# A change to a kernel

A Trainium2 kernel in raw Bass. Each change is traced through the code before it is run; then its result is given, and at the end why.

## The inputs

The reference program's inputs, by name, type and shape:

~~~text
x: float32 [12500, 64]
src: int32 [400000]
dst: int32 [400000]
edge_attr_32: float32 [400000, 32]
L0_gnn_u: float32 [16, 32]
L0_gnn_W1: float32 [192, 64]
L0_gnn_b1: float32 [64]
L0_gnn_W2: float32 [160, 64]
L0_gnn_b2: float32 [64]
L1_gnn_W1: float32 [64, 64]
L1_gnn_b1: float32 [64]
L1_gnn_We1: float32 [32, 64]
L1_gnn_be1: float32 [64]
L1_gnn_bias1: float32 [64]
L1_gnn_W2: float32 [64, 64]
L1_gnn_b2: float32 [64]
L1_gnn_We2: float32 [32, 64]
L1_gnn_be2: float32 [64]
L1_gnn_bias2: float32 [64]
L1_gnn_g1: float32 [64]
L1_gnn_beta1: float32 [64]
L1_gnn_g2: float32 [64]
L1_gnn_beta2: float32 [64]
~~~

## The kernel

This version passes the check below. Parts that the changes do not touch are left out, as marked.

~~~python
import concourse.bass as bass
from concourse import mybir
from contextlib import ExitStack
N, E, P, F, C, G = 12500, 400000, 128, 64, 32, 32
TILES = E // P
S = 5
STEPS = TILES // S
RING = 4
HEAD = 1 + RING
ITERS = (STEPS - HEAD) // RING
assert STEPS == HEAD + ITERS * RING
USES = [len(range(u, STEPS, RING)) for u in range(RING)]
NB = -(-N // P)
NPAD = NB * P
GB = 7
NG = NB // GB
GW = GB * F
REST = N - (NB - 1) * P
PARTS = 3
WIN = PARTS * F // 2
STACK = 3
SPAN = NPAD + P
W0 = F + C
CAT = F + C + 2
ROWS = 125
PER = TILES // ROWS
SCRATCH = 3 * PER * P
EPS = 1e-5
def build(nc, a, out):
    fp32, i32, bf16 = mybir.dt.float32, mybir.dt.int32, mybir.dt.bfloat16
    ALU, ACT, AX = mybir.AluOpType, mybir.ActivationFunctionType, mybir.AxisListType
    ctx = ExitStack()
    with ctx:
        def sb(name, shape, dt=fp32):
            return ctx.enter_context(nc.sbuf_tensor(name, shape, dt))
        def ps(name, shape):
            return ctx.enter_context(nc.psum_tensor(name, shape, fp32))
        def sem(name):
            return ctx.enter_context(nc.semaphore(name))
        def dram(name, shape, dt=fp32):
            return nc.dram_tensor(name, shape, dt).ap()
        source_table = [dram(f"source_table{l}", (NPAD, F)) for l in range(3)]
# ... lines 43 to 47 left out
        along = sb("along", [P, P])
        tri = sb("tri", [P, P])
        ident = sb("ident", [P, P])
        before = sb("before", [P, P])
# ... lines 52 to 68 left out
        first = sb("first", [P, NB + 1])
# ... lines 70 to 100 left out
        tile_rows = xflat[:, 0:2 * GB * P].bitcast(i32).rearrange("p (h q e) -> p h q e", h=2, e=P)
        is_less = xflat[:, 2 * GB * P:3 * GB * P].rearrange("p (q e) -> p q e", e=P)
        xt = sb("xt", [F, 2, GB * P])
        b_rows = sb("b_rows", [P, 2, GB, F])
        index = sb("index", [P, RING, S], i32)
        rows = sb("rows", [P, RING, S, F])
        at = 0
        def part(n, parts=P):
            nonlocal at
            at += n
            return scratch[0:parts, at - n:at]
        eat = part(RING * 2 * P, STACK * C).rearrange("p (u n e) -> p u n e", u=RING, n=2)
# ... lines 113 to 116 left out
        hit = sb("hit", [P, 2, S, P])
        summed_in = sb("summed_in", [P, 2, S, F])
        message = sb("message", [P, RING, S, W0])
        node_idx = sb("node_idx", [P, 2, GB], i32)
        fetched = sb("fetched", [P, 2, GB, W0])
        cat = sb("cat", [P, 2, GB, CAT])
        window_b = window.rearrange("p u s w -> p (u s w)").bitcast(bf16)\
            .rearrange("p (u s w) -> p u s w", u=RING, s=S)
        terms_b = by_rank[:, 0:NB * WIN].bitcast(bf16).rearrange("p (b w) -> p b w", b=NB)
        def within(of, at, n, parts=P):
            return of[:, :, :, :].rearrange("p u s w -> p (u s w)")[0:parts, at:at + n]
        cat_t = sb("cat_t", [CAT, 2, GB * P])
# ... lines 129 to 136 left out
        pre_ps = ps("pre_ps", [P, 2, 512])
        sum_ps = ps("sum_ps", [P, 4, 512])
        turn_ps = sum_ps[:, 2:4, :]
        out_ps = ps("out_ps", [P, 512])
        stat_ps = ps("stat_ps", [P, 512])
        turn = turn_ps.rearrange("p h n -> p (h n)")
        stage = [of[:, 0:GB * W0].rearrange("p (q w) -> p q w", w=W0) for of in
                 (rows.rearrange("p u s f -> p (u s f)"), hit.rearrange("p h s e -> p (h s e)"))]
        pre_wide = pre_ps[:, :, :].rearrange("p h n -> p (h n)")
        weights_in = sem("weights_in")
        firsts_in = sem("firsts_in")
        dst_in = sem("dst_in")
        xt_in = [sem(f"xt_in{h}") for h in range(2)]
        xn_in = sem("xn_in")
        tile_rows_in = [sem(f"tile_rows_in{h}") for h in range(2)]
        b_out = [sem(f"b_out{h}") for h in range(2)]
# ... lines 153 to 181 left out
        places_kept = sem("places_kept")
        cleared = sem("cleared")
        slot = range(RING)
        index_in = {u: sem(f"index_in_{u}") for u in (0, 2)}
        rows_in = [[sem(f"rows_in{l}_{u}") for u in slot] for l in range(3)]
        eat_in = {u: sem(f"eat_in_{u}") for u in (0, 2)}
        ea_in = [sem(f"ea_in_{u}") for u in slot]
        window_in = [sem(f"window_in_{u}") for u in slot]
        place_row_in = [sem(f"place_row_in_{u}") for u in slot]
# ... lines 191 to 193 left out
        pre_done = sem("pre_done")
        added = sem("added")
        message_made = sem("message_made")
# ... lines 197 to 200 left out
        tile_summed = [sem(f"tile_summed{l}") for l in range(3)]
        tile_added = [sem(f"tile_added{l}") for l in range(3)]
# ... lines 203 to 229 left out
        class Count:
            def __init__(self, engine, own):
                self.engine, self.own, self.base, self.n = engine, own, 0, 0
            def note(self, ins):
                ins.then_inc(self.own, 1)
                self.n += 1
            def wait(self):
                self.engine.wait_ge(self.own, self.base + self.n)
            def link(self, ins):
                self.note(ins)
                self.wait()
        def loop(engine, times, body, count=None, per=None):
            start = count.n if count else 0
            body(0, True)
# ... lines 244 to 252 left out
                count.base, count.n = 0, begin + times * per
        class Step:
            def __init__(self, i, j):
                self.i, self.j = i, j
                self.number, self.slot, self.turn = i * RING + j, j % RING, i + j // RING
                self.half = j % 2
                self.pair = self.slot - self.half
            def __add__(self, d):
                return Step(self.i, self.j + d)
            @property
            def opens_pair(self):
                return self.half == 0
            @property
            def both(self):
                return 1 if isinstance(self.number, int) and self.number == STEPS - 1 else 2
            @property
            def real(self):
                return not isinstance(self.number, int) or 0 <= self.number < STEPS
            def loads(self, l, each=16):
                return (self.turn + l * USES[self.slot]) * each + each
            def pair_loads(self, l=0):
                return (self.turn + l * USES[self.pair]) * 16 + 16
        def pipeline(engine, body, lead=0, lag=0):
            for n in range(-lead, HEAD):
                body(Step(0, n))
            tail = -(-lead // RING) or 1
            with engine.Fori(1, ITERS + 1 - tail) as i:
                for j in range(1, RING + 1):
                    body(Step(i, j))
            for n in range(STEPS - tail * RING, STEPS + lag):
                body(Step(0, n))
        def wait(engine, on, value):
            if not isinstance(value, int) or value > 0:
                engine.wait_ge(on, value)
        def column(table, k):
            return table[:, bass.ds(k, 1)]
        def over(row, shape, axis):
            return row.unsqueeze(axis).to_broadcast(shape)
        block = ctx.enter_context(nc.Block())
        def wait_for_table(engine, l):
            if l == 0:
                engine.wait_ge(b_out[1], 16 * NG // 2)
            else:
                engine.wait_ge(table_out[l - 1], 16 * (NG, NG // 2)[l - 1])
        def store_b(sp, g):
            sp.dma_start(source_table[0][g * GB * P:(g + 1) * GB * P, :].rearrange("(b p) f -> p b f", p=P),
                         b_rows[:, g % 2, :, :]).then_inc(b_out[g % 2], 16)
        def turned(g):
            to = (turn, pre_wide)[g % 2]
            return to[:, 0:GB * P].rearrange("p (q w) -> p q w", w=P)
        @block.sync
        def _(sp):
            rank_regs = [ctx.enter_context(sp.register(f"rank{s}")) for s in range(S)]
            sp.dma_start(tile_firsts[:, :], a["first_steps"].rearrange("(q c) -> q c", c=PER)).then_inc(firsts_in, 16)
            loads = [
                (w_ab[:, 0:F], a["L0_gnn_W1"][0:F, :]), (w_ab[:, F:2 * F], a["L0_gnn_W1"][F:2 * F, :]),
                *((w_edge[n * C:(n + 1) * C, n * F:(n + 1) * F], a["L0_gnn_W1"][2 * F:2 * F + C, :]) for n in range(STACK)),
# ... lines 310 to 326 left out
            for to, of in loads:
                sp.dma_start(to, of).then_inc(weights_in, 16)
            assert len(loads) == N_WEIGHTS
            sp.dma_start(dst_i, a["dst_steps"].rearrange("(q c) e -> q (c e)", c=PER)).then_inc(dst_in, 16)
            sp.dma_start(tile_behind[:, :], a["behind_steps"].rearrange("(q c) -> q c", c=PER)).then_inc(dst_in, 16)
            for g in range(NG):
                h = g % 2
                if g >= 2:
                    sp.wait_ge(ab_done, g - 1)
                sp.dma_start(xt[:, h, :], a["x_t"][:, g * GB * P:(g + 1) * GB * P]).then_inc(xt_in[h], 16)
                if g >= 1:
                    sp.wait_ge(ab_kept, g)
                    store_b(sp, g - 1)
            sp.wait_ge(ab_kept, NG)
            store_b(sp, NG - 1)
            def load_index(m):
                sp.dma_start(index[:, m.slot:m.slot + m.both, :], a["src_steps"][bass.ds(m.number, m.both), :, :]
                             .rearrange("k p s -> p k s")).then_inc(index_in[m.slot], 16)
            for n in range(0, RING, 2):
                load_index(Step(0, n))
            sp.wait_ge(places_b_made, 1)
            sp.dma_start(place_rows.rearrange("(q c) e -> q (c e)", c=PER), places_b).then_inc(places_out, 16)
# ... lines 349 to 360 left out
            for h in range(2):
                sp.wait_ge(b_out[h], 16 * NG // 2)
            for l in range(3):
                if l:
                    wait_for_table(sp, l)
                def steps(at, l=l):
                    m = at + 6
                    early = l == 0 and isinstance(m.number, int) and m.number < RING
                    if m.real and m.opens_pair and not early:
                        for u in range(2):
                            wait(sp, rows_in[l][m.slot + u], m.turn * (16 * S))
                        load_index(m)
                    m = at + 5
                    if l == 0 and m.real:
                        wait(sp, pre_done, m.number - RING + 1)
                        sp.reg_load(rank_regs, tile_ranks[:, bass.ds(m.number * S, S)])
                        for s in range(S):
                            r = sp.snap(rank_regs[s], min_val=0, max_val=NPAD)
                            sp.dma_start(window[:, m.slot, s, :], ranked[bass.ds(r, P), :])\
                                .then_inc(window_in[m.slot], 16)
                        wait(sp, spread_made, m.number - RING + 1)
                        sp.dma_start(place_row[:, m.slot, :], place_rows[bass.ds(m.number * S, S), :]
                                     .rearrange("s e -> (s e)").partition_broadcast(P))\
                            .then_inc(place_row_in[m.slot], 16)
                    m = at + 4
                    if l == 0 and m.real and m.opens_pair:
                        wait(sp, pre_done, m.number - RING + 2)
                        sp.dma_start(eat[:, m.slot:m.slot + m.both, :, :],
                                     a["edge_t_steps"][bass.ds(m.number, m.both), :, :, :]
                                     .rearrange("k c n e -> c k n e")).then_inc(eat_in[m.slot], 16)
                    if l == 1 and m.real:
                        wait(sp, tile_summed[l], (m.number - RING + 1) * S)
                        sp.dma_start(message[:, m.slot, :, F:W0], a["edge_steps"][bass.ds(m.number, 1), :, :, :]
                                     .rearrange("k p s c -> (k p) s c")).then_inc(ea_in[m.slot], 16)
                pipeline(sp, steps, lead=6)
                for g in range(NG):
                    sp.wait_ge(rank_kept[l], g + 1)
                    sp.dma_start(sums[l][g * GB * P:(g + 1) * GB * P, :].rearrange("(b p) w -> p b w", p=P),
# ... lines 399 to 426 left out
        def _(pool):
            for m in (tri, ident, before, shift, wrap, ones):
                nc.gpsimd.memset(m[:, :], 0.0 if m in (ident, shift, wrap) else 1.0).then_inc(pool_step, 1)
            nc.gpsimd.memset(unreal[:, :], -1.0).then_inc(pool_step, 1)
            exact = dict(allow_small_or_imprecise_dtypes=True)
            nc.gpsimd.iota(along[:, :], pattern=[[1, P]], base=0, channel_multiplier=0, **exact).then_inc(consts, 1)
            nc.gpsimd.iota(node[:, :], pattern=[[P, NB]], base=0, channel_multiplier=1, **exact).then_inc(consts, 1)
            nc.gpsimd.iota(lane[:, :], pattern=[[1, 1]], base=0, channel_multiplier=1, **exact).then_inc(consts, 1)
            pool.wait_ge(pool_step, 7)
            for m, op, fill, base, ch, st in ((tri, ALU.is_ge, 0.0, 0, 1, -1), (ident, ALU.not_equal, 1.0, 0, 1, -1),
                                              (before, ALU.is_ge, 0.0, -1, -1, 1), (shift, ALU.not_equal, 1.0, -1, 1, -1),
                                              (wrap, ALU.not_equal, 1.0, P - 1, 1, -1),
                                              (unreal, ALU.is_ge, 0.0, -REST, 1, 0)):
                nc.gpsimd.affine_select(out=m[:, :], in_=m[:, :], compare_op=op, fill=fill, base=base,
                                        pattern=[[st, P]], channel_multiplier=ch).then_inc(consts, 1)
            pool.wait_ge(tile_known, 1)
            dst_rows = a["dst_rows"]
            for g in range(NG):
                if g >= 2:
                    pool.wait_ge(rows_compared, g - 1)
                for q in range(GB):
                    b = g * GB + q
                    nc.gpsimd.indirect_dma_start(
                        tile_rows[:, g % 2, q, :], None, dst_rows[:, :],
                        bass.IndirectOffsetOnAxis(ap=tile_of[:, b:b + 1], axis=0)).then_inc(tile_rows_in[g % 2], 16)
            pool.wait_ge(place_known, 1)
            pool.wait_ge(ab_kept, NG)
            pool.wait_ge(term_low, NG)
            for b in range(NB):
                nc.gpsimd.indirect_dma_start(
                    ranked[:, :], bass.IndirectOffsetOnAxis(ap=place[:, b:b + 1], axis=0),
                    terms[:, b, :], None).then_inc(ranked_out, 16)
            for h in range(2):
                pool.wait_ge(b_out[h], 16 * NG // 2)
            for l in range(3):
                def steps(at, l=l):
                    wait(pool, added if l == 0 else tile_summed[l],
                         (at.number - RING + 1) * (1 if l == 0 else S))
                    pool.wait_ge(index_in[at.pair], at.pair_loads(l))
                    pool.nop(nofuse=True)
                    for s in range(S):
                        to = message[:, at.slot, s, 0:F] if l == 1 else rows[:, at.slot, s, :]
                        nc.gpsimd.indirect_dma_start(
                            to, None, source_table[l][:, :],
                            bass.IndirectOffsetOnAxis(ap=index[:, at.slot, s:s + 1], axis=0))\
                            .then_inc(rows_in[l][at.slot], 16)
                pipeline(pool, steps)
                for g in range(NG):
                    h = g % 2
                    if g >= 2:
                        pool.wait_ge(cat_made[l], g - 1)
                    nc.gpsimd.tensor_copy(node_idx[:, h, :], rank_i[:, g * GB:(g + 1) * GB]).then_inc(idx_copied[l], 1)
                    pool.wait_ge(idx_copied[l], g + 1)
                    pool.wait_ge(sums_out[l][h], 16 * (g // 2 + 1))
                    pool.nop(nofuse=True)
                    for q in range(GB):
                        nc.gpsimd.indirect_dma_start(
                            fetched[:, h, q, 0:width[l]], None, sums[l][0:(g + 1) * GB * P, :],
                            bass.IndirectOffsetOnAxis(ap=node_idx[:, h, q:q + 1], axis=0))\
                            .then_inc(fetched_in[l][h], 16)
        @block.tensor
        def _(pe):
# ... lines 489 to 495 left out
            mm(stat_ps[:, 128:128 + NB], before[:, :], t[0][:, :], start=True, stop=True)
            mm(stat_ps[:, 256:256 + NB], ones[:, :], t[0][:, :], start=True, stop=True).then_inc(prefixed, 1)
            pe.wait_ge(weights_in, 16 * N_WEIGHTS)
            pe.wait_ge(globals_ready, 1)
# ... lines 500 to 512 left out
            mm(stat_ps[:, 0:NB], shift[:, :], first[:, 0:NB], start=True, stop=False)
            mm(stat_ps[:, 0:NB], wrap[:, :], first[:, 1:NB + 1], start=False, stop=True).then_inc(last_ps, 1)
            pe.wait_ge(some_known, 1)
            mm(stat_ps[:, 128:128 + NB], before[:, :], some[:, :], start=True, stop=True)
            mm(stat_ps[:, 256:256 + NB], ones[:, :], some[:, :], start=True, stop=True).then_inc(rank_ps, 1)
            pe.wait_ge(moves_known, 1)
            mm(out_ps[0:ROWS, 0:1], tri[0:ROWS, 0:ROWS], moves_upto[:, PER - 1:PER], start=True, stop=True)\
# ... lines 520 to 526 left out
                nc.tensor.transpose(turn_ps[:, c % 2, 0:ROWS], starts[:, c * P:(c + 1) * P], ident[0:ROWS, 0:ROWS])\
                    .then_inc(places_turned, 1)
            def before_relu(m):
                pe.wait_ge(eat_in[m.pair], m.pair_loads())
                wait(pe, added, m.number - 1)
                pe.wait_ge(spread_made, m.number + 1)
                pe.wait_ge(window_in[m.slot], m.loads(0, 16 * S))
                for q in range(0, S, STACK):
                    n = min(STACK, S - q)
                    mm(pre_ps[:, m.half, q * F:(q + n) * F], eat[0:n * C, m.slot, q // STACK, :],
                       w_edge[0:n * C, 0:n * F], start=True, stop=False)
                    for s in range(q, q + n):
                        for c in range(PARTS):
                            one = mm(pre_ps[:, m.half, s * F:(s + 1) * F], spread[:, m.half, s, :],
                                     window_b[:, m.slot, s, c * F:(c + 1) * F], start=False,
                                     stop=(c == PARTS - 1 and s == q + n - 1))
                one.then_inc(pre_done, 1)
            for l in range(3):
                w = width[l]
                def steps(at, l=l, w=w):
                    if l == 0 and (at + 2).real:
                        before_relu(at + 2)
                    if not at.real:
                        return
                    if l == 0:
                        pe.wait_ge(message_made, at.number + 1)
                    else:
                        pe.wait_ge(rows_in[l][at.slot], at.loads(0, 16 * S))
                        if l == 1:
                            pe.wait_ge(ea_in[at.slot], at.loads(0))
                    pe.wait_ge(hit_made[l], at.number + 1)
                    for s in range(S):
                        wait(pe, tile_added[l], at.number * S + (s - 3))
                        mm(sum_ps[0:w, (at.j * S + s) % 4, 0:P], (message if l < 2 else rows)[:, at.slot, s, 0:w],
                           hit[:, at.half, s, :], start=True, stop=True).then_inc(tile_summed[l], 1)
                pipeline(pe, steps, lead=2 if l == 0 else 0)
                pe.wait_ge(tile_added[l], TILES)
                for g in range(NG):
                    if g >= 2:
# ... lines 566 to 596 left out
                def column_sums(g, l, opens=False):
                    pe.wait_ge(node_kept[l], g + 1)
                    mm(stat_ps[:, 0:GW], ones[:, :], conv[:, bass.ds(g * GB, GB), :].rearrange("p q f -> p (q f)"),
                       start=opens, stop=False)
                loop(pe, NG // 2, groups)
                if l:
# ... lines 603 to 606 left out
                    def square_sums(i, peeled, l=l):
                        for h in range(2):
                            pe.wait_ge(squared[l], i * 2 + h + 1)
                            mm(stat_ps[:, 0:GW], ones[:, :], z[:, h, :, :].rearrange("p q f -> p (q f)"),
                               start=(peeled and h == 0), stop=False).then_inc(square_used[l], 1)
                    loop(pe, NG // 2, square_sums)
                    mm(stat_ps[:, (GB - 1) * F:GW], unreal[:, :], z[:, 1, GB - 1, :], start=False, stop=True)\
                        .then_inc(stat_done, 1)
        @block.scalar
        def _(act):
            copy = nc.scalar.copy
            for g in range(NG):
                h = g % 2
                of = (turn, pre_wide)[h][:, 0:GB * P].rearrange("p (q w) -> p q w", w=P)
                act.wait_ge(ab_done, g + 1)
                if g >= 2:
                    act.wait_ge(term_low, g - 1)
                copy(y[:, h, :, :], of[:, :, 0:F])
                copy(terms_b[:, g * GB:(g + 1) * GB, 0:F], of[:, :, 0:F]).then_inc(term_high, 1)
                if g >= 2:
                    act.wait_ge(b_out[h], 16 * (g // 2))
                copy(b_rows[:, h, :, :], of[:, :, F:P]).then_inc(ab_kept, 1)
                act.wait_ge(term_rest, g + 1)
                copy(terms_b[:, g * GB:(g + 1) * GB, F:2 * F], y[:, h, :, :]).then_inc(term_mid, 1)
            for l in range(3):
                w = width[l]
                def steps(at):
                    act.wait_ge(added, at.number + 1)
                    wait(act, tile_summed[0], (at.number - RING + 1) * S)
                    nc.scalar.activation(message[:, at.slot, :, 0:F], summed_in[:, at.half, :, :], ACT.Relu)\
                        .then_inc(message_made, 1)
                if l == 0:
                    pipeline(act, steps)
                for g in range(NG):
                    act.wait_ge(rank_turned[l], g + 1)
                    if g >= 2:
                        act.wait_ge(sums_out[l][g % 2], 16 * (g // 2))
                    copy(stage[g % 2][:, :, 0:w], turned(g)[:, :, 0:w]).then_inc(rank_kept[l], 1)
                def groups(i, peeled, l=l):
                    for h in range(2):
                        g = i * 2 + h
                        act.wait_ge(cat_turned[l], g + 1)
                        if not peeled:
                            act.wait_ge(node_out[l], i * 2 + h - 1)
                        copy(cat_t[:, h, :], turn[0:CAT, 0:GB * P]).then_inc(cat_t_made[l], 1)
                        if l == 0 and not (peeled and h == 0):
                            root(g - 1)
                def root(g):
                    act.wait_ge(var_made, g + 1)
                    nc.scalar.activation(m7[:, 3, :], m7[:, 2, :], ACT.Sqrt, bias=eps[:, :], scale=1.0 / F)\
                        .then_inc(dev_made, 1)
# ... lines 658 to 660 left out
                if l:
                    def squares(i, peeled, l=l):
                        for h in range(2):
                            g = i * 2 + h
                            act.wait_ge(centred[l], g + 1)
                            if not peeled:
                                act.wait_ge(square_used[l], i * 2 + h - 1)
                            nc.scalar.activation(z[:, h, :, :], conv[:, bass.ds(g * GB, GB), :], ACT.Square)\
                                .then_inc(squared[l], 1)
                    loop(act, NG // 2, squares)
                    act.wait_ge(bn_var_made, l)
                    nc.scalar.activation(dev[:, :], var[:, :], ACT.Sqrt, bias=eps[:, :], scale=1.0 / N)\
                        .then_inc(bn_dev_made, 1)
            def last_roots(i, peeled):
                act.wait_ge(last_var_made, i + 1)
                nc.scalar.activation(m14[:, 3, :], m14[:, 2, :], ACT.Sqrt, bias=eps[:, :], scale=1.0 / F)\
                    .then_inc(last_dev_made, 1)
            loop(act, NG // 2, last_roots)
        @block.vector
        def _(dve):
            V = nc.vector
            count = Count(dve, dve_step)
            link = count.link
            def after_norm(src, centre, result, m, n, var_sem, dev_sem, done, g):
                wide = [P, n, F]
                link(V.tensor_reduce(m[:, 0, :], src, AX.X, ALU.add))
                link(V.tensor_scalar(m[:, 1, :], m[:, 0, :], 1.0 / F, None, ALU.mult))
                link(V.tensor_tensor(centre, src, over(m[:, 1, :], wide, 2), ALU.subtract))
                link(V.tensor_tensor(src, centre, centre, ALU.mult))
                V.tensor_reduce(m[:, 2, :], src, AX.X, ALU.add).then_inc(var_sem, 1)
                dve.wait_ge(dev_sem, g + 1)
                link(V.reciprocal(m[:, 4, :], m[:, 3, :]))
                V.tensor_tensor(result, centre, over(m[:, 4, :], wide, 2), ALU.mult).then_inc(done, 1)
            def prefix():
                link(V.tensor_copy(t[1][:, :], stat_ps[:, 256:256 + NB]))
                link(V.tensor_tensor_scan(t[2][:, :], ones[:, 0:NB], t[1][:, :], 0.0, ALU.mult, ALU.add))
                link(V.tensor_tensor(t[3][:, :], t[2][:, :], t[1][:, :], ALU.subtract))
                link(V.tensor_tensor(t[3][:, :], t[3][:, :], stat_ps[:, 128:128 + NB], ALU.add))
# ... lines 699 to 736 left out
            def compare(i, peeled):
                for h in range(2):
# ... lines 739 to 748 left out
                    link(V.tensor_tensor(is_less, tile_rows[:, h, :, :],
                                         over(node[:, bass.ds(g * GB, GB)], [P, GB, P], 2), ALU.is_lt))
                    V.tensor_reduce(t[5][:, bass.ds(g * GB, GB)], is_less, AX.X, ALU.add).then_inc(rows_compared, 1)
            loop(dve, NG // 2, compare, count)
            dve.wait_ge(rows_compared, NG)
# ... lines 754 to 765 left out
            link(V.tensor_tensor(t[5][:, :], t[5][:, :], some[:, :], ALU.mult))
            V.tensor_tensor(place[:, :], t[5][:, :], t[4][:, :], ALU.add).then_inc(place_known, 1)
            dve.wait_ge(row_moves_ps, 1)
            link(V.tensor_copy(row_moves[:, :], out_ps[0:ROWS, 0:1]))
# ... lines 770 to 776 left out
            for l in range(3):
# ... lines 778 to 780 left out
                    dve.wait_ge(places_kept, PER)
                    dve.wait_ge(ranks_in, 16)
                V.memset(by_rank[:, :], 0.0).then_inc(by_rank_cleared, 1)
                def steps(at, l=l, w=w):
                    o, m = at + 3, at + 1
                    if at.real:
                        dve.reg_load(add_regs, tile_ranks[:, bass.ds(at.number * S, S)])
                    if l == 0 and o.real:
                        dve.wait_ge(place_row_in[o.slot], o.loads(0))
                        wait(dve, pre_done, o.number - 1)
                        V.tensor_scalar(spread[:, o.half, :, :].rearrange("p s e -> p (s e)"), place_row[:, o.slot, :],
                                        lane[:, 0:1], None, ALU.is_equal).then_inc(spread_made, 1)
                    if l == 0 and m.real:
                        dve.wait_ge(pre_done, m.number + 1)
                        dve.wait_ge(rows_in[0][m.slot], m.loads(0, 16 * S))
                        wait(dve, message_made, m.number - 1)
                        V.tensor_tensor(summed_in[:, m.half, :, :].rearrange("p s f -> p (s f)"),
                                        pre_ps[:, m.half, 0:S * F],
                                        rows[:, m.slot, :, :].rearrange("p s f -> p (s f)"), ALU.add)\
                            .then_inc(added, 1)
                    if m.real:
                        wait(dve, tile_summed[l], (m.number - 1) * S)
                        V.tensor_tensor(hit[:, m.half, :, :], over(along[:, :], [P, S, P], 1),
                                        over(edge_place[:, bass.ds(m.number * S, S)], [P, S, P], 2), ALU.is_equal)\
                            .then_inc(hit_made[l], 1)
                    if at.real:
                        for s in range(S):
                            r = dve.snap(add_regs[s], min_val=0, max_val=NPAD)
                            at_rank = by_rank[0:w, bass.ds(r, P)]
                            dve.wait_ge(tile_summed[l], at.number * S + s + 1)
                            if isinstance(at.number, int) and at.number == 0 and s == 0:
                                dve.wait_ge(by_rank_cleared, l + 1)
                            else:
                                dve.wait_ge(tile_added[l], at.number * S + s)
                            V.tensor_tensor(at_rank, at_rank, sum_ps[0:w, (at.j * S + s) % 4, 0:P], ALU.add)\
                                .then_inc(tile_added[l], 1)
                pipeline(dve, steps, lead=3 if l == 0 else 1)
                def inputs_of(i, h, l):
                    g = i * 2 + h
                    blocks = bass.ds(g * GB, GB)
                    dve.wait_ge(fetched_in[l][h], i * (16 * GB) + 16 * GB)
                    mask = some[:, blocks]
                    if l == 0:
                        V.tensor_tensor(cat[:, h, :, 0:F], fetched[:, h, :, 0:F], over(mask, [P, GB, F], 2),
                                        ALU.mult).then_inc(cat_made[l], 1)
                    else:
                        if l == 1:
                            link(V.tensor_tensor(edge_cat[:, blocks, 0:C], fetched[:, h, :, F:W0],
                                                 over(mask, [P, GB, C], 2), ALU.mult))
                        count.note(V.tensor_tensor(cat[:, h, :, 0:F], fetched[:, h, :, 0:F],
                                                   over(mask, [P, GB, F], 2), ALU.mult))
                        V.tensor_copy(cat[:, h, :, F:CAT], edge_cat[:, blocks, :])
                        count.wait()
                        V.tensor_tensor(cat[:, h, :, 0:F], cat[:, h, :, 0:F], (xn if l == 1 else conv)[:, blocks, :],
                                        ALU.add).then_inc(cat_made[l], 1)
                def outputs_of(i, h, l):
                    g = i * 2 + h
# ... lines 838 to 869 left out
                    def centre(i, peeled, l=l):
                        for h in range(2):
                            some_blocks = conv[:, bass.ds((i * 2 + h) * GB, GB), :]
                            V.tensor_tensor(some_blocks, some_blocks, over(mean[:, :], [P, GB, F], 1), ALU.subtract)\
                                .then_inc(centred[l], 1)
# ... lines 875 to 881 left out
                    def scale(i, peeled):
                        pair = conv[:, bass.ds(i * 2 * GB, 2 * GB), :]
                        link(V.tensor_tensor(pair, pair, over(gain[:, :], [P, 2 * GB, F], 1), ALU.mult))
                        V.tensor_tensor(pair, pair, over(rows_b[:, 2, :], [P, 2 * GB, F], 1), ALU.add)\
                            .then_inc(conv_ready, 1)
                    loop(dve, NG // 2, scale, count)
            def result(i, peeled):
                pair = bass.ds(i * 2 * GB, 2 * GB)
                yy, zz = (v[:, :, :, :].rearrange("p h q f -> p (h q) f") for v in (y, z))
                link(V.tensor_tensor(yy, conv[:, pair, :], over(gain[:, :], [P, 2 * GB, F], 1), ALU.mult))
                link(V.tensor_tensor(yy, yy, over(rows_b[:, 5, :], [P, 2 * GB, F], 1), ALU.add))
                link(V.tensor_tensor(yy, yy, xn[:, pair, :], ALU.add))
                after_norm(yy, zz, conv[:, pair, :], m14, 2 * GB, last_var_made, last_dev_made, final_made, i)
            loop(dve, NG // 2, result, count)
N_CONSTS = 9
N_WEIGHTS = 28
def kernel(**inputs):
# ... lines 899 to 910 left out
    tiles = ea.reshape(TILES, P, C)[::-1].reshape(STEPS, S, P, C)
    arrays["edge_steps"] = np.ascontiguousarray(tiles.transpose(0, 2, 1, 3))
# ... lines 913 to 916 left out
    handles = {n: nc.dram_tensor(f"in_{n}", v.shape, mybir.dt.from_np(v.dtype), kind="ExternalInput").ap()
               for n, v in arrays.items()}
    out = nc.dram_tensor("out", (N, F), mybir.dt.float32, kind="ExternalOutput").ap()
# ... lines 920 to 923 left out
~~~

## The check

Each version is built for the chip and then run in the instruction-level simulator with its race detector on. The run must end, and the outputs must be finite and agree with the reference within bounds. A version can fail by a data race, a semaphore race, a deadlock, NaN or inf, wrong values, a read of memory that it has not written, or a refusal by the build. The simulator fills memory that was never written with NaN and refuses most reads of bytes that still belong to an earlier tile.

## Change 1, to the kernel above

~~~diff
--- before.py
+++ after.py
@@ -5,11 +5,16 @@
 TILES = E // P
 S = 5
 STEPS = TILES // S
-RING = 4
-HEAD = 1 + RING
-ITERS = (STEPS - HEAD) // RING
-assert STEPS == HEAD + ITERS * RING
-USES = [len(range(u, STEPS, RING)) for u in range(RING)]
+RING = 5
+CYCLE = 30
+CYCLES = -(-STEPS // CYCLE)
+USES = len(range(0, STEPS, RING))
+FAR = STEPS // CYCLE
+FAR_TILES = (2, 5, 5)
+FAR_BY_SP = (0, 14, 14)
+CHUNK = 4
+CHUNKS = P // CHUNK
+TURNS = CYCLE // RING
 NB = -(-N // P)
 NPAD = NB * P
 GB = 7
@@ -101,8 +106,9 @@
         tile_rows = xflat[:, 0:2 * GB * P].bitcast(i32).rearrange("p (h q e) -> p h q e", h=2, e=P)
         is_less = xflat[:, 2 * GB * P:3 * GB * P].rearrange("p (q e) -> p q e", e=P)
         xt = sb("xt", [F, 2, GB * P])
+        far_index = xt[0:1, 0, 0:S * P].bitcast(i32)
         b_rows = sb("b_rows", [P, 2, GB, F])
-        index = sb("index", [P, RING, S], i32)
+        index = sb("index", [P, CYCLE, S], i32)
         rows = sb("rows", [P, RING, S, F])
         at = 0
         def part(n, parts=P):
@@ -119,6 +125,7 @@
         message = sb("message", [P, RING, S, W0])
         node_idx = sb("node_idx", [P, 2, GB], i32)
         fetched = sb("fetched", [P, 2, GB, W0])
+        far = fetched.rearrange("p h q w -> p (h q w)")[:, 0:S * W0].rearrange("p (s w) -> p s w", w=W0)
         cat = sb("cat", [P, 2, GB, CAT])
         window_b = window.rearrange("p u s w -> p (u s w)").bitcast(bf16)\
             .rearrange("p (u s w) -> p u s w", u=RING, s=S)
@@ -143,6 +150,8 @@
         stage = [of[:, 0:GB * W0].rearrange("p (q w) -> p q w", w=W0) for of in
                  (rows.rearrange("p u s f -> p (u s f)"), hit.rearrange("p h s e -> p (h s e)"))]
         pre_wide = pre_ps[:, :, :].rearrange("p h n -> p (h n)")
+        along_ps = out_ps[:, 0:P]
+        tile_sum = [sum_ps[:, s, 0:P] for s in range(4)] + [stat_ps[:, 0:P]]
         weights_in = sem("weights_in")
         firsts_in = sem("firsts_in")
         dst_in = sem("dst_in")
@@ -182,9 +191,13 @@
         places_kept = sem("places_kept")
         cleared = sem("cleared")
         slot = range(RING)
-        index_in = {u: sem(f"index_in_{u}") for u in (0, 2)}
-        rows_in = [[sem(f"rows_in{l}_{u}") for u in slot] for l in range(3)]
-        eat_in = {u: sem(f"eat_in_{u}") for u in (0, 2)}
+        index_in = [sem(f"index_in_{t}") for t in range(TURNS)]
+        rows_in = [sem(f"rows_in_{u}") for u in slot]
+        far_index_in = sem("far_index_in")
+        far_by_sp = sem("far_by_sp")
+        far_by_act = sem("far_by_act")
+        far_by_pool = sem("far_by_pool")
+        eat_in = [sem(f"eat_in_{u}") for u in slot]
         ea_in = [sem(f"ea_in_{u}") for u in slot]
         window_in = [sem(f"window_in_{u}") for u in slot]
         place_row_in = [sem(f"place_row_in_{u}") for u in slot]
@@ -253,34 +266,65 @@
                 count.base, count.n = 0, begin + times * per
         class Step:
             def __init__(self, i, j):
+                i, j = i + j // CYCLE, j % CYCLE
                 self.i, self.j = i, j
-                self.number, self.slot, self.turn = i * RING + j, j % RING, i + j // RING
-                self.half = j % 2
-                self.pair = self.slot - self.half
+                self.number, self.slot, self.half = i * CYCLE + j, j % RING, j % 2
+                self.turn = i * TURNS + j // RING
+                self.far = j == CYCLE - 1 and not (isinstance(i, int) and i >= FAR)
             def __add__(self, d):
                 return Step(self.i, self.j + d)
             @property
-            def opens_pair(self):
-                return self.half == 0
-            @property
-            def both(self):
-                return 1 if isinstance(self.number, int) and self.number == STEPS - 1 else 2
-            @property
             def real(self):
                 return not isinstance(self.number, int) or 0 <= self.number < STEPS
-            def loads(self, l, each=16):
-                return (self.turn + l * USES[self.slot]) * each + each
-            def pair_loads(self, l=0):
-                return (self.turn + l * USES[self.pair]) * 16 + 16
-        def pipeline(engine, body, lead=0, lag=0):
-            for n in range(-lead, HEAD):
+            def loads(self):
+                return self.turn * 16 + 16
+            def row_loads(self, l):
+                turn = self.turn if self.slot < RING - 1 else self.i * (TURNS - 1) + self.j // RING
+                return (turn + l * (USES if self.slot < RING - 1 else USES - FAR)) * (16 * S) + 16 * S
+            def index_loads(self, l):
+                t = self.j // RING
+                return (self.i + l * len(range(t, USES, TURNS))) * 16 + 16
+            def far_loads(self, n, before):
+                return self.i * (16 * n) + 16 * (before + n)
+        def pipeline(engine, body, lead=0):
+            for n in range(-lead, CYCLE):
                 body(Step(0, n))
-            tail = -(-lead // RING) or 1
-            with engine.Fori(1, ITERS + 1 - tail) as i:
-                for j in range(1, RING + 1):
+            with engine.Fori(1, CYCLES - 2) as i:
+                for j in range(CYCLE):
                     body(Step(i, j))
-            for n in range(STEPS - tail * RING, STEPS + lag):
+            for n in range((CYCLES - 2) * CYCLE, STEPS):
                 body(Step(0, n))
+        def load_far_rows(engine, regs, at, l, chunks, landed):
+            first, end = chunks
+            n, tiles = end - first, FAR_TILES[l]
+            if not at.real or isinstance(at.i, int) and at.i >= FAR:
+                return
+            for k in range(n):
+                if 1 + k * (CYCLE - 5) // n == at.j:
+                    if k == 0:
+                        engine.wait_ge(far_index_in, at.i * 16 + (16 * FAR * l + 16))
+                    p0 = (first + k) * CHUNK
+                    engine.reg_load(regs, far_index[:, p0 * S:(p0 + CHUNK) * S])
+                    for p in range(CHUNK):
+                        for tile in range(tiles):
+                            r = engine.snap(regs[p * S + tile], min_val=0, max_val=N - 1)
+                            engine.dma_start(far[p0 + p:p0 + p + 1, tile, 0:F], source_table[l][bass.ds(r, 1), :])\
+                                .then_inc(landed, 16)
+        def far_before(l, of):
+            return FAR * sum(of(k) for k in range(l))
+        def far_sp_rows(l):
+            return FAR_BY_SP[l] * CHUNK * FAR_TILES[l]
+        def far_act_rows(l):
+            return FAR_TILES[l] * P - far_sp_rows(l)
+        def far_pool_rows(l):
+            return S - FAR_TILES[l]
+        def wait_for_rows(engine, at, l):
+            if not at.far:
+                engine.wait_ge(rows_in[at.slot], at.row_loads(l))
+                return
+            for of, landed in ((far_sp_rows, far_by_sp), (far_act_rows, far_by_act), (far_pool_rows, far_by_pool)):
+                if of(l):
+                    engine.wait_ge(landed, at.far_loads(of(l), far_before(l, of)))
         def wait(engine, on, value):
             if not isinstance(value, int) or value > 0:
                 engine.wait_ge(on, value)
@@ -303,6 +347,7 @@
         @block.sync
         def _(sp):
             rank_regs = [ctx.enter_context(sp.register(f"rank{s}")) for s in range(S)]
+            far_regs = [ctx.enter_context(sp.register(f"far{s}")) for s in range(CHUNK * S)]
             sp.dma_start(tile_firsts[:, :], a["first_steps"].rearrange("(q c) -> q c", c=PER)).then_inc(firsts_in, 16)
             loads = [
                 (w_ab[:, 0:F], a["L0_gnn_W1"][0:F, :]), (w_ab[:, F:2 * F], a["L0_gnn_W1"][F:2 * F, :]),
@@ -340,9 +385,9 @@
             sp.wait_ge(ab_kept, NG)
             store_b(sp, NG - 1)
             def load_index(m):
-                sp.dma_start(index[:, m.slot:m.slot + m.both, :], a["src_steps"][bass.ds(m.number, m.both), :, :]
-                             .rearrange("k p s -> p k s")).then_inc(index_in[m.slot], 16)
-            for n in range(0, RING, 2):
+                sp.dma_start(index[:, m.j:m.j + RING, :], a["src_steps"][bass.ds(m.number, RING), :, :]
+                             .rearrange("k p s -> p k s")).then_inc(index_in[m.j // RING], 16)
+            for n in range(0, 3 * RING, RING):
                 load_index(Step(0, n))
             sp.wait_ge(places_b_made, 1)
             sp.dma_start(place_rows.rearrange("(q c) e -> q (c e)", c=PER), places_b).then_inc(places_out, 16)
@@ -362,15 +407,20 @@
                 sp.wait_ge(b_out[h], 16 * NG // 2)
             for l in range(3):
                 if l:
+                    sp.wait_ge(tile_summed[l - 1], TILES)
+                    for n in range(0, 3 * RING, RING):
+                        load_index(Step(0, n))
                     wait_for_table(sp, l)
                 def steps(at, l=l):
+                    m = at + 3 * RING
+                    if at.real and m.real and m.slot == 0:
+                        wait(sp, tile_summed[l], (m.number - CYCLE + RING) * S)
+                        load_index(m)
+                    if at.real and at.j == 0 and not (isinstance(at.i, int) and at.i >= FAR):
+                        wait(sp, tile_summed[l], at.number * S)
+                        sp.dma_start(far_index, a["src_steps"][bass.ds(at.number + CYCLE - 1, 1), :, :]
+                                     .rearrange("k p s -> k (p s)")).then_inc(far_index_in, 16)
                     m = at + 6
-                    early = l == 0 and isinstance(m.number, int) and m.number < RING
-                    if m.real and m.opens_pair and not early:
-                        for u in range(2):
-                            wait(sp, rows_in[l][m.slot + u], m.turn * (16 * S))
-                        load_index(m)
-                    m = at + 5
                     if l == 0 and m.real:
                         wait(sp, pre_done, m.number - RING + 1)
                         sp.reg_load(rank_regs, tile_ranks[:, bass.ds(m.number * S, S)])
@@ -382,16 +432,20 @@
                         sp.dma_start(place_row[:, m.slot, :], place_rows[bass.ds(m.number * S, S), :]
                                      .rearrange("s e -> (s e)").partition_broadcast(P))\
                             .then_inc(place_row_in[m.slot], 16)
-                    m = at + 4
-                    if l == 0 and m.real and m.opens_pair:
-                        wait(sp, pre_done, m.number - RING + 2)
-                        sp.dma_start(eat[:, m.slot:m.slot + m.both, :, :],
-                                     a["edge_t_steps"][bass.ds(m.number, m.both), :, :, :]
-                                     .rearrange("k c n e -> c k n e")).then_inc(eat_in[m.slot], 16)
+                        wait(sp, pre_done, m.number - RING + 1)
+                        sp.dma_start(eat[:, m.slot, :, :],
+                                     a["edge_t_steps"][bass.ds(m.number, 1), :, :, :]
+                                     .rearrange("k c n e -> (k c) n e")).then_inc(eat_in[m.slot], 16)
+                    m = at + 5
                     if l == 1 and m.real:
-                        wait(sp, tile_summed[l], (m.number - RING + 1) * S)
-                        sp.dma_start(message[:, m.slot, :, F:W0], a["edge_steps"][bass.ds(m.number, 1), :, :, :]
+                        if m.far:
+                            wait(sp, tile_summed[l], (m.number - CYCLE + 1) * S)
+                        else:
+                            wait(sp, tile_summed[l], (m.number - RING + 1) * S)
+                        sp.dma_start((far[:, :, F:W0] if m.far else message[:, m.slot, :, F:W0]),
+                                     a["edge_steps"][bass.ds(m.number, 1), :, :, :]
                                      .rearrange("k p s c -> (k p) s c")).then_inc(ea_in[m.slot], 16)
+                    load_far_rows(sp, far_regs, at, l, (0, FAR_BY_SP[l]), far_by_sp)
                 pipeline(sp, steps, lead=6)
                 for g in range(NG):
                     sp.wait_ge(rank_kept[l], g + 1)
@@ -460,16 +514,24 @@
                 pool.wait_ge(b_out[h], 16 * NG // 2)
             for l in range(3):
                 def steps(at, l=l):
-                    wait(pool, added if l == 0 else tile_summed[l],
-                         (at.number - RING + 1) * (1 if l == 0 else S))
-                    pool.wait_ge(index_in[at.pair], at.pair_loads(l))
+                    if at.far:
+                        wait(pool, tile_summed[l], (at.number - CYCLE + 1) * S)
+                    elif l == 0:
+                        wait(pool, added, at.number - RING + 1)
+                    else:
+                        wait(pool, tile_summed[l], (at.number - RING + 1) * S)
+                    if at.slot == 0:
+                        pool.wait_ge(index_in[at.j // RING], at.index_loads(l))
                     pool.nop(nofuse=True)
-                    for s in range(S):
-                        to = message[:, at.slot, s, 0:F] if l == 1 else rows[:, at.slot, s, :]
+                    for s in range(FAR_TILES[l] if at.far else 0, S):
+                        to = far[:, s, 0:F] if at.far else\
+                            message[:, at.slot, s, 0:F] if l == 1 else rows[:, at.slot, s, :]
                         nc.gpsimd.indirect_dma_start(
                             to, None, source_table[l][:, :],
-                            bass.IndirectOffsetOnAxis(ap=index[:, at.slot, s:s + 1], axis=0))\
-                            .then_inc(rows_in[l][at.slot], 16)
+                            bass.IndirectOffsetOnAxis(ap=index[:, at.j, s:s + 1], axis=0))\
+                            .then_inc(far_by_pool if at.far else rows_in[at.slot], 16)
+                if l:
+                    wait_for_table(pool, l)
                 pipeline(pool, steps)
                 for g in range(NG):
                     h = g % 2
@@ -527,10 +589,10 @@
                 nc.tensor.transpose(turn_ps[:, c % 2, 0:ROWS], starts[:, c * P:(c + 1) * P], ident[0:ROWS, 0:ROWS])\
                     .then_inc(places_turned, 1)
             def before_relu(m):
-                pe.wait_ge(eat_in[m.pair], m.pair_loads())
+                pe.wait_ge(eat_in[m.slot], m.loads())
                 wait(pe, added, m.number - 1)
                 pe.wait_ge(spread_made, m.number + 1)
-                pe.wait_ge(window_in[m.slot], m.loads(0, 16 * S))
+                pe.wait_ge(window_in[m.slot], m.turn * (16 * S) + 16 * S)
                 for q in range(0, S, STACK):
                     n = min(STACK, S - q)
                     mm(pre_ps[:, m.half, q * F:(q + n) * F], eat[0:n * C, m.slot, q // STACK, :],
@@ -551,13 +613,14 @@
                     if l == 0:
                         pe.wait_ge(message_made, at.number + 1)
                     else:
-                        pe.wait_ge(rows_in[l][at.slot], at.loads(0, 16 * S))
+                        wait_for_rows(pe, at, l)
                         if l == 1:
-                            pe.wait_ge(ea_in[at.slot], at.loads(0))
+                            pe.wait_ge(ea_in[at.slot], at.loads())
                     pe.wait_ge(hit_made[l], at.number + 1)
                     for s in range(S):
-                        wait(pe, tile_added[l], at.number * S + (s - 3))
-                        mm(sum_ps[0:w, (at.j * S + s) % 4, 0:P], (message if l < 2 else rows)[:, at.slot, s, 0:w],
+                        wait(pe, tile_added[l], at.number * S + (s - 4))
+                        mm(tile_sum[s][0:w, :], far[:, s, 0:w] if at.far else
+                           (message if l < 2 else rows)[:, at.slot, s, 0:w],
                            hit[:, at.half, s, :], start=True, stop=True).then_inc(tile_summed[l], 1)
                 pipeline(pe, steps, lead=2 if l == 0 else 0)
                 pe.wait_ge(tile_added[l], TILES)
@@ -615,6 +678,7 @@
         @block.scalar
         def _(act):
             copy = nc.scalar.copy
+            far_regs = [ctx.enter_context(act.register(f"far_act{s}")) for s in range(CHUNK * S)]
             for g in range(NG):
                 h = g % 2
                 of = (turn, pre_wide)[h][:, 0:GB * P].rearrange("p (q w) -> p q w", w=P)
@@ -630,13 +694,18 @@
                 copy(terms_b[:, g * GB:(g + 1) * GB, F:2 * F], y[:, h, :, :]).then_inc(term_mid, 1)
             for l in range(3):
                 w = width[l]
-                def steps(at):
-                    act.wait_ge(added, at.number + 1)
-                    wait(act, tile_summed[0], (at.number - RING + 1) * S)
-                    nc.scalar.activation(message[:, at.slot, :, 0:F], summed_in[:, at.half, :, :], ACT.Relu)\
-                        .then_inc(message_made, 1)
+                def steps(at, l=l):
+                    load_far_rows(act, far_regs, at, l, (FAR_BY_SP[l], CHUNKS), far_by_act)
+                    if l == 0:
+                        act.wait_ge(added, at.number + 1)
+                        if not at.far:
+                            wait(act, tile_summed[0], (at.number - RING + 1) * S)
+                        nc.scalar.activation(far[:, :, 0:F] if at.far else message[:, at.slot, :, 0:F],
+                                             summed_in[:, at.half, :, :], ACT.Relu).then_inc(message_made, 1)
+                wait_for_table(act, l)
                 if l == 0:
-                    pipeline(act, steps)
+                    act.wait_ge(b_out[0], 16 * NG // 2)
+                pipeline(act, steps)
                 for g in range(NG):
                     act.wait_ge(rank_turned[l], g + 1)
                     if g >= 2:
@@ -781,26 +850,27 @@
                     dve.wait_ge(places_kept, PER)
                     dve.wait_ge(ranks_in, 16)
                 V.memset(by_rank[:, :], 0.0).then_inc(by_rank_cleared, 1)
+                link(V.tensor_copy(along_ps, along[:, :]))
                 def steps(at, l=l, w=w):
                     o, m = at + 3, at + 1
                     if at.real:
                         dve.reg_load(add_regs, tile_ranks[:, bass.ds(at.number * S, S)])
                     if l == 0 and o.real:
-                        dve.wait_ge(place_row_in[o.slot], o.loads(0))
+                        dve.wait_ge(place_row_in[o.slot], o.loads())
                         wait(dve, pre_done, o.number - 1)
                         V.tensor_scalar(spread[:, o.half, :, :].rearrange("p s e -> p (s e)"), place_row[:, o.slot, :],
                                         lane[:, 0:1], None, ALU.is_equal).then_inc(spread_made, 1)
                     if l == 0 and m.real:
                         dve.wait_ge(pre_done, m.number + 1)
-                        dve.wait_ge(rows_in[0][m.slot], m.loads(0, 16 * S))
+                        wait_for_rows(dve, m, l)
                         wait(dve, message_made, m.number - 1)
-                        V.tensor_tensor(summed_in[:, m.half, :, :].rearrange("p s f -> p (s f)"),
-                                        pre_ps[:, m.half, 0:S * F],
-                                        rows[:, m.slot, :, :].rearrange("p s f -> p (s f)"), ALU.add)\
+                        V.tensor_tensor(summed_in[:, m.half, :, :],
+                                        pre_ps[:, m.half, 0:S * F].rearrange("p (s f) -> p s f", f=F),
+                                        far[:, :, 0:F] if m.far else rows[:, m.slot, :, :], ALU.add)\
                             .then_inc(added, 1)
                     if m.real:
                         wait(dve, tile_summed[l], (m.number - 1) * S)
-                        V.tensor_tensor(hit[:, m.half, :, :], over(along[:, :], [P, S, P], 1),
+                        V.tensor_tensor(hit[:, m.half, :, :], over(along_ps, [P, S, P], 1),
                                         over(edge_place[:, bass.ds(m.number * S, S)], [P, S, P], 2), ALU.is_equal)\
                             .then_inc(hit_made[l], 1)
                     if at.real:
@@ -812,7 +882,7 @@
                                 dve.wait_ge(by_rank_cleared, l + 1)
                             else:
                                 dve.wait_ge(tile_added[l], at.number * S + s)
-                            V.tensor_tensor(at_rank, at_rank, sum_ps[0:w, (at.j * S + s) % 4, 0:P], ALU.add)\
+                            V.tensor_tensor(at_rank, at_rank, tile_sum[s][0:w, :], ALU.add)\
                                 .then_inc(tile_added[l], 1)
                 pipeline(dve, steps, lead=3 if l == 0 else 1)
                 def inputs_of(i, h, l):
~~~

### Trace

1. Hunks in order.
 - Constants: RING 5, CYCLE 30, FAR, CHUNK, TURNS.
 - `far_index` on `xt`; `index` becomes [P, 30, 5].
 - `far` on `fetched`.
 - `along_ps` on `out_ps`; `tile_sum` uses four `sum_ps` banks plus `stat_ps`.
 - Semaphores: `index_in` per turn, `rows_in` per slot, `far_*`, `eat_in` per slot.
 - `Step`, `pipeline`, `load_far_rows`, the counts and `wait_for_rows`.
 - SP: registers, index loads, far index, per-step `eat`, edge rows into `far`, and a share of the far rows.
 - Pool: waits, far tiles, `wait_for_table`.
 - PE: waits and banks.
 - ACT: far rows, and a pipeline in every layer.
 - DVE: `along_ps` copy, far operand, banks.

2. Constants. TILES = 3125, STEPS = 625, CYCLES = 21, USES = 125, FAR = 20, TURNS = 6. `pipeline` runs 0..29, then i = 1..18 (30..569), then 570..624. That is 625 steps, each once. `Step(0, -1)` becomes i = -1, j = 29 with number -1, and `real` excludes it on the engines that lead.

3. Index ring. Does `load_index` overwrite live indices? For m = at + 15 it waits for `(m.number - CYCLE + RING) * S`. At m = 30 that is 25 tiles, so steps 0..4, the former holders, are summed and their gathers have landed. `index_loads`: residues 0..4 hold 21 loads and residue 5 holds 20, matching `len(range(t, USES, TURNS))`. The first three loads of a later layer follow `sp.wait_ge(tile_summed[l - 1], TILES)`. Nothing is left open there.

4. Row counts. Slot 4 has 125 steps, 20 of them far, so 105 use `rows_in[4]`. Step 24 has turn 4; step 34 has i = 1, j = 4 and turn 5. Pool reaches step 34 only after `added` 30 or 150 summed tiles, so step 24's count is consumed by then. The far gathers use `far_by_pool` and cannot mix with it.

5. Far row counts. Layer 0: ACT issues 32*4*2 = 256 and Pool 3. Layers 1 and 2: SP issues 14*4*5 = 280 and ACT 18*4*5 = 360, together 640. `1 + k * (CYCLE - 5) // n` lies in 1..25, so each chunk is issued once a cycle. `far_before` carries whole layers. The sums agree.

6. `far` and `far_index` reuse. `far_index` for cycle i+1 waits `tile_summed[l] >= at.number * S`, so the previous far step is summed. SP and ACT then wait `far_index_in` before the first chunk, which orders their writes after PE's read of `far`. In layer 0 DVE reads `far`, ACT overwrites it after `added`, and PE reads after `message_made`. Against `fetched`: `far` takes 480 of 1344 columns; its gathers follow `sums_out`, and the next layer's far writes follow `table_out`. Any earlier alias of `fetched` would be in left-out lines and is not judged.

7. PSUM. 2 + 4 + 1 + 1 banks make 8. Tile k of position s reuses its bank from tile k - 5, and PE waits for `tile_added >= k - 4`, which is exactly that tile's add. `hit` takes one PSUM input (`along_ps`) and one SBUF input, within the Trainium skill's limit of one PSUM tensor input for VectorE. `out_ps` is read during the steps, and PE's later groups follow `tile_added` TILES. The group bodies are left out.

8. `eat`, window and place row in layer 0. SP at m waits `pre_done >= m.number - 4`, so step m - 5 has been consumed before its slot and semaphore are used again. Place rows are likewise guarded by `spread_made`. Each of these semaphores has its earlier wait met before the next increment.

9. Edge rows in layer 1. Is `ea_in` equally protected? Every step, far or not, increments `ea_in[m.slot]`, and PE waits `pe.wait_ge(ea_in[at.slot], at.loads())`. Steps 24 and 29 both have slot 4, with turns 4 and 5. PE needs 80 for step 24 and 96 for step 29.
 SP issues step 24's load at at = 19, after `tile_summed >= 100`. It issues step 29's load at at = 24. There `m.far` selects `(m.number - CYCLE + 1) * S` = 0, so no wait is emitted. An ordinary step 29 would have waited for 125 tiles, which would prove that PE had passed step 24's wait.

10. Do other SP waits close this? At at = 20 the index load for 35 waits for 50 tiles, and step 25's edge load waits for 105. At at = 21, 22 and 23 the edge loads wait for 110, 115 and 120. At at = 24, m = 39 has slot 4, so there is no index load; the window branch is for layer 0 only. `load_far_rows` waits only on `far_index_in`, at its first chunk at j = 1. The greatest fact known is 120 tiles, steps 0..23. Step 24's load may still be in flight and PE may not have passed its wait for 80.

11. What follows on `ea_in[4]`. Before step 24's load it stands at 64. Two 16-increment DMAs can now climb from 64 to 96 together, and PE's wait for 80 can be met by a mixture of their increments. The destinations differ (`message[:, 4, :, F:W0]` and `far[:, :, F:W0]`), so the weaker wait suits the memory but not the shared semaphore.
 The Trainium skill on DMA says that two DMAs in flight on one semaphore can pass such a wait before the first has fully landed, and that issue order on the same queue does not order completion. Hence SP's program order does not close it. If the count is reached early, PE also reads unlanded edge columns.

12. A middle cycle: steps 30i + 24 and 30i + 29 behave the same. At i = 1, step 59 waits for (59 - 29)*5 = 150 tiles, while PE's passing of step 54 needs evidence of 271. SP has at most 270, from step 58's load. The last far step, 599, repeats it. After a far step, step 34 waits for 150 tiles, so that side is ordered.

13. Deadlock. SP waits at at = 30 for 150 tiles; PE's steps up to 29 need windows only up to 31, issued by at = 25. ACT waits for the far index at j = 1, after finishing j = 0, so SP's wait can be met. DVE needs far rows for step 29 while at step 28, and ACT issued them by j = 25. No cycle appears.

14. Operands and space. A far row moves [1, 64] into `far[p:p+1, tile, 0:F]`, matching shapes. The 20 extra registers on SP and on ACT have no printed limit. `index`, `rows` and `message` grow about 3.6 KiB; the SBUF total cannot be formed.

15. Weighing. The one fault found is in layer 1: `ea_in[4]` shared by the unconfirmed load of step 24 and the early load of step 29, with no ordering wait. It occurs in every cycle that has a far step, and a detector that judges by order rather than timing should meet it at the first. A semaphore race is forecast ahead of any stale read that might follow. The remaining doubt is whether the detector treats two DMAs from one queue as ordered.

Verdict before the run: it fails with a semaphore race (chance of passing: 17 in 100).

### Result

The version failed with a semaphore race.

~~~text
SemaphoreRace: SP (I-7500) increments semaphore 165:ea_in_4 from 80 to 96 and is not ordered after PE (I-31342)'s wait for it >= 80, which can be met by SP (I-7207) (incremented it to 80) and also by this update: on hardware the wait may pass after either.
~~~

## Trying a fix

Step 9 found it: SP (I-7207) is step 24's edge load raising `ea_in_4` to 80, SP (I-7500) step 29's raising it to 96, PE (I-31342) step 24's wait. The far load needs evidence of 125 tiles; restoring the ordinary wait supplies it without changing counts.

~~~diff
--- before.py
+++ after.py
@@ -439,8 +439,5 @@
                     m = at + 5
                     if l == 1 and m.real:
-                        if m.far:
-                            wait(sp, tile_summed[l], (m.number - CYCLE + 1) * S)
-                        else:
-                            wait(sp, tile_summed[l], (m.number - RING + 1) * S)
+                        wait(sp, tile_summed[l], (m.number - RING + 1) * S)
                         sp.dma_start((far[:, :, F:W0] if m.far else message[:, m.slot, :, F:W0]),
                                      a["edge_steps"][bass.ds(m.number, 1), :, :, :]
~~~

At `at` = 24 SP now waits for 125 tiles, which PE reaches only after its wait for 80, so the step to 96 is ordered. Step 24's inputs do not depend on anything SP issues later, so no deadlock should follow. The same holds in each cycle. Later far loads also keep their memory guard. The remaining risk is a second fault in layers 1 or 2, hidden so far, especially among aliases in left-out lines. Chance of passing: 80 in 100.

The patched version passed the check.

The run confirms that 125 summed tiles before step 29's edge load clear the reported race, and no second fault showed; the patched version was not run on a chip. The try says that the load needs evidence of 125 tiles; 121 would be enough, since the 121st tile is the first of step 24 and PE sums it only after the wait for 80. The patch cures the fault and keeps the far buffer. It gives up the chance to issue that edge load before step 24 is summed. Another place to mend would be a semaphore of its own for the far edge loads, with `ea_in[4]` counting only the steps of slot 4 that are not far, as the `turn` in `row_loads` does.

## Why change 1 failed

For a wait for at least a count, an increment that it did not count is safe when ordered after the wait, or after the increments that the wait counted. Step 29's increment was ordered after neither: the message reports that it is not ordered after PE's wait for 80, and SP issues it without waiting for step 24's load to land. Before the change `(m.number - RING + 1) * S` stood on each edge load. A chip could be harmed too: the Trainium skill's DMA page says that two in-flight DMAs on one semaphore can satisfy a wait before the first has landed, so PE could read stale edge columns.

The trace in hindsight. Steps 9 to 11 decided the case, and they hold: step 9 set the wait value of 0, for which no wait is emitted, beside the ordinary one, step 10 bounded what the other SP waits show, and step 11 gave the counts.

The result settles step 15's doubt "whether the detector treats two DMAs from one queue as ordered": it does not take queue order as enough here. Steps 6 and 7 left earlier aliases of `fetched` and later users of `out_ps` to lines left out, and step 14 formed no SBUF total. The first message concerns none of these, and the patched version passed the check with all of them as they were.

To carry over. When a change sends some loads of a ring to a separate buffer with a longer reuse period and loosens their wait to match, check that each load is still ordered after the consumer's previous wait on the semaphore that those loads share with the ring, or after the full increments that this wait counts.
